# A change to a kernel

A Trainium2 kernel in raw Bass. Each change is traced through the code before it is run; then its result is given, and at the end why.

## The inputs

From the reference program:

~~~python
kernel_name = 'mk_hybrid_d1_jaxref_r8_76cd62'
~~~

The reference program's inputs, by name, type and shape:

~~~text
L0_attn_a_hidden_states: float32 [2, 1024, 512]
L0_attn_a_w_q_down: float32 [512, 192]
L0_attn_a_w_q_up_nope: float32 [192, 4096]
L0_attn_a_w_q_up_rope: float32 [192, 2048]
L0_attn_a_w_kv_down: float32 [512, 64]
L0_attn_a_w_k_rope: float32 [512, 64]
L0_attn_a_w_uk: float32 [4096, 64]
L0_attn_a_w_uv: float32 [4096, 64]
L0_attn_a_w_out: float32 [4096, 512]
L0_attn_b_Wq: float32 [512, 512]
L0_attn_b_Wkv: float32 [512, 256]
L0_attn_b_Wo: float32 [512, 512]
L0_attn_b_bo: float32 [512]
L0_ffn_Wq: float32 [64, 512]
L0_ffn_Wr: float32 [48, 64]
L0_ffn_aux_keys: float32 [128, 64]
L0_ffn_aux_values: float32 [128, 512]
L0_ffn_Wvd: float32 [32, 512]
L0_ffn_Wvu: float32 [512, 32]
L0_ffn_Wu1: float32 [128, 512]
L0_ffn_bu1: float32 [128]
L0_ffn_Wu2: float32 [1, 128]
L0_ffn_bu2: float32 [1]
L0_ffn_gate_w1: float32 []
L0_ffn_gate_bias: float32 []
L0_ffn_log_rel: float32 [128]
~~~

## The kernel

This version passes the check below. Parts that the changes do not touch are left out, as marked.

~~~python
from contextlib import ExitStack
import numpy as np
import concourse.bass as bass
from concourse import mybir
F32 = mybir.dt.float32
BF16 = mybir.dt.bfloat16
ALU = mybir.AluOpType
ACT = mybir.ActivationFunctionType
AX = mybir.AxisListType.X
P = 128
D = 512
KD = D // P
NB = 2
S = 1024
T = NB * S
NT = T // P
TB = S // P
EPS = 1e-5
NEG = -1e30
H = 32
QL = 192
QC = QL // 2
KVL = 64
DN = 128
DR = 64
# ... lines 26 to 28 left out
G = 8
HD = 16
REP = H // G
BOT, RDIM, NSLOT, VB = 64, 48, 128, 32
UH = D // 4
RING_P = 4
LAG = 3
def groups_of(t):
    return [(0, t + 1)] if t < 4 else [(0, 4), (4, t + 1)]
class Shape:
    def __init__(self, heads, tiles_per_chunk, on_act):
        self.heads, self.tpc = heads, tiles_per_chunk
        self.units = [(b, t, h) for b in range(NB) for t in range(TB) for h in range(heads)]
        self.nu = len(self.units)
        self.chunks_per_batch = TB // tiles_per_chunk
        self.nchunk = NB * self.chunks_per_batch
        self.groups = []
        for u, (b, t, h) in enumerate(self.units):
            for j0, j1 in groups_of(t):
                self.groups.append((u, j0, j1, on_act(len(self.groups), u, j0, j1)))
        self.first_group = [next(n for n, g in enumerate(self.groups) if g[0] == u) for u in range(self.nu)]
        self.first_group.append(len(self.groups))
        assert len(self.groups) % 2 == 0
    def chunk_of(self, u):
        b, t, _ = self.units[u]
        return b * self.chunks_per_batch + t // self.tpc
    def last_unit(self, k):
        return (k + 1) * self.tpc * self.heads - 1
    def evacuated(self, n_groups, by_act):
        turn = sum(g[3] == by_act for g in self.groups)
        if n_groups < 0:
            return self.evacuated(n_groups + len(self.groups), by_act) - turn
        return sum(g[3] == by_act for g in self.groups[:n_groups])
def build(nc, io):
    top = ExitStack()
    with top:
        def keep(name, shape, dt=F32):
            return top.enter_context(nc.sbuf_tensor(name, shape, dt))
        X = keep("X", [P, NT, D])
        ident = keep("ident", [P, P])
        ident_b = keep("ident_b", [P, P], BF16)
        causal_b = keep("causal_b", [P, P], BF16)
        consts = dict(X=X, ident=ident, ident_b=ident_b, causal_b=causal_b)
        with ExitStack() as latent:
            kt = {n: latent.enter_context(nc.sbuf_tensor(n, s, F32)) for n, s in (
# ... lines 74 to 81 left out
        with ExitStack() as grouped:
            vtok = grouped.enter_context(nc.sbuf_tensor("vtok", [P, NB * G, TB, HD], F32))
            scratch = (nc.dram_tensor("query_parts", (3, D, T), BF16).ap(),
                       nc.dram_tensor("key_parts", (3, NB * G, HD, S), BF16).ap())
# ... lines 86 to 88 left out
def scope(nc, ctx, tag):
    def sb(name, shape, dt=F32):
        return ctx.enter_context(nc.sbuf_tensor(f"{tag}_{name}", shape, dt))
    def ps(name, shape, dt=F32):
        return ctx.enter_context(nc.psum_tensor(f"{tag}_{name}", shape, dt))
    held = []
    def clear():
        nc.clear_and_free_semaphores(held)
        nc.all_engine_barrier()
    ctx.callback(clear)
    def sem(name):
        held.append(nc.alloc_semaphore(f"{tag}_{name}"))
        return held[-1]
    return sb, ps, sem
class Norm:
    def __init__(self, nc, ctx, tag, X, ident):
        sb, ps, sem = scope(nc, ctx, tag)
        self.X, self.ident = X, ident
# ... lines 107 to 153 left out
def latent_inputs(nc, io, consts, kt):
    X, ident = consts["X"], consts["ident"]
    with ExitStack() as ctx:
        sb, ps, sem = scope(nc, ctx, "li")
# ... lines 158 to 170 left out
        w_loaded = sem("w_loaded")
# ... lines 172 to 180 left out
        block = ctx.enter_context(nc.Block())
        @block.sync
        def _(sp):
            for c in range(4):
                sp.dma_start(X[:, 4 * c:4 * c + 4, :], x_in[:, 4 * c:4 * c + 4, :]).then_inc(x_loaded[c], 16)
            sp.dma_start(cosk[:], io["cos_tok"]).then_inc(table_loaded, 16)
            sp.dma_start(sink[:], io["sin_tok"]).then_inc(table_loaded, 16)
        @block.gpsimd
        def _(pool):
            pool.dma_start(ident[:], io["identity"]).then_inc(const_loaded, 16)
            pool.dma_start(maskf[:], io["causal"]).then_inc(const_loaded, 16)
            pool.dma_start(wqd[:], io["w_q_down"].rearrange("(k p) n -> p k n", p=P)).then_inc(w_loaded, 16)
            pool.dma_start(wkv[:, :, 0:DR], io["w_k_rope"].rearrange("(k p) n -> p k n", p=P)).then_inc(w_loaded, 16)
            pool.dma_start(wkv[:, :, DR:P], io["w_kv_down"].rearrange("(k p) n -> p k n", p=P)).then_inc(w_loaded, 16)
            pool.wait_ge(const_loaded, 32)
            pool.tensor_copy(consts["ident_b"][:], ident[:]).then_inc(consts_cast, 1)
            pool.tensor_copy(consts["causal_b"][:], maskf[:]).then_inc(consts_cast, 1)
        @block.vector
        def _(dve):
# ... lines 200 to 214 left out
            for half, op in ((0, ALU.subtract), (1, ALU.add)):
                dve.wait_ge(prod_ready, 2 + 2 * half)
                to = ktok[:, :, 0:DR].rearrange("p t (q h i) -> p t q h i", q=2, h=2)[:, :, :, half, :]
                a, b = (tmp[:, 2 * half + n].rearrange("p t (q i) -> p t q i", q=2) for n in range(2))
                for q in range(2):
                    last = dve.tensor_tensor(to[:, :, q, :], a[:, :, q, :], b[:, :, q, :], op)
# ... lines 221 to 228 left out
        def _(act):
# ... lines 230 to 251 left out
        def _(pe):
# ... lines 253 to 292 left out
def attention_loop(nc, consts, shape, tag, turns, side):
    X, ident = consts["X"], consts["ident"]
    sh = shape
    NU, NGR, NK = sh.nu, len(sh.groups), sh.nchunk
    CW = sh.tpc * P
    M = P // sh.heads
    with ExitStack() as ctx:
        sb, ps, sem = scope(nc, ctx, tag)
        prob = sb("prob", [P, RING_P, S])
# ... lines 302 to 308 left out
        misc = ps("misc", [P, 2, 512])
        scores_ready = sem("scores_ready")
# ... lines 311 to 314 left out
        prob_ready = sem("prob_ready")
# ... lines 316 to 318 left out
        pv_ready = sem("pv_ready")
        head_out_ready = sem("head_out_ready")
        proj_ready = sem("proj_ready")
        x_added = sem("x_added")
        side.allocate(sb, sem, misc, scores_ready, pv_ready, proj_ready)
        items = list(side.items)
        for k in range(NK):
            at = sh.last_unit(k) + LAG + 1
            items.append((at % NU, "pv", k if at < NU else k - NK))
            for n in range(sh.tpc):
                at = sh.last_unit(k) + LAG + 2 + n
                items.append((at % NU, "proj", k * sh.tpc + n if at < NU else (k - NK) * sh.tpc + n))
        items.sort(key=lambda x: x[0])
# ... lines 332 to 338 left out
        def last_in_bank(item, first, last, draining=False):
            at = len(items) if draining else place(item)
# ... lines 341 to 357 left out
        def run(engine, step, drain):
            for s in range(NU):
                step(0, s, True, False)
            with engine.Fori(1, turns - 1) as i:
                for s in range(NU):
                    step(i, s, False, False)
            for s in range(NU):
                step(turns - 1, s, False, True)
            drain(turns)
        block = ctx.enter_context(nc.Block())
        @block.tensor
        def _(pe):
            side.tensor_setup(pe)
            def scores(i, s, first):
                b, t, h = sh.units[s]
                side.tensor_scores_wait(pe, i, s)
                if not (first and s < 2):
                    pe.wait_ge(exp_done, i * NU + s - 1)
                n = (t + 1) * P
                for c0 in range(0, n, 512):
                    c1 = min(c0 + 512, n)
                    lhsT, rhs = side.score_operands(b, t, h, c0, c1)
                    pe.matmul(score[:, s % 2, c0:c1], lhsT, rhs, start=True, stop=(c1 < n))
                pe.matmul(score[:, s % 2, n - P:n], consts["ident_b"][:], consts["causal_b"][:],
                          start=False, stop=True).then_inc(scores_ready, 1)
            def transposes(i, u):
                uu = u % NU
                pe.wait_ge(prob_ready, i * NU + u + 1)
                for g in range(sh.first_group[uu], sh.first_group[uu + 1]):
                    _, j0, j1, _ = sh.groups[g]
# ... lines 388 to 396 left out
            def pv(i, k, bank):
# ... lines 398 to 404 left out
                for j in range(jn):
                    q0 = max(0, j - c * sh.tpc) * P
                    for h in range(sh.heads):
                        last = pe.matmul(misc[h * M:(h + 1) * M, bank, q0:CW], side.value_operand(b, j, h),
                                         probT[:, kk % 2, h, j, q0:CW], start=(j == 0), stop=(j == jn - 1),
                                         skip_group_check=True)
# ... lines 411 to 446 left out
        def read_out(eng, copy, i, u, by_act):
            uu = u % NU
            k = sh.chunk_of(uu)
            _, t, h = sh.units[uu]
            for g in range(sh.first_group[uu], sh.first_group[uu + 1]):
                _, j0, j1, act_has = sh.groups[g]
# ... lines 453 to 459 left out
                q0 = (t % sh.tpc) * P
# ... lines 461 to 463 left out
        def _(dve):
# ... lines 465 to 467 left out
            def step(i, s, first, last):
# ... lines 469 to 471 left out
                dve.reduce_max(negmax[:, s % RING_P:s % RING_P + 1], score[:, s % 2, 0:n], AX,
                               negate=True).then_inc(negmax_ready, 1)
# ... lines 474 to 487 left out
            def add(i, item):
                n = item[2]
                tile = X[:, n % NT, :]
                dve.wait_ge(proj_ready, i * NT + n + 1)
                if not (isinstance(i, int) and i * NT + n == 0):
                    dve.wait_ge(x_added, i * NT + n)
                bank = place(item) % 2
                dve.tensor_tensor(tile, tile, misc[:, bank, :], ALU.add).then_inc(x_added, 1)
# ... lines 496 to 506 left out
            run(dve, step, drain)
        @block.scalar
        def _(act):
            side.scalar_setup(act)
            def head_copy(i, item):
                k = item[2]
                bank = place(item) % 2
                act.wait_ge(pv_ready, i * NK + k + 1)
                if not (isinstance(i, int) and i == 0 and k < 2):
                    act.wait_ge(proj_ready, i * NT + (k - 1) * sh.tpc)
                act.copy(head_out[:, k % 2, :], misc[:, bank, 0:CW]).then_inc(head_out_ready, 1)
# ... lines 518 to 545 left out
            run(act, step, drain)
        @block.gpsimd
        def _(pool):
            side.gpsimd_setup(pool)
            def normalise(i, u):
# ... lines 551 to 555 left out
                pool.tensor_scalar(prob[:, r, 0:n], prob[:, r, 0:n], rinv[:, r:r + 1], 1.0,
                                   ALU.mult, ALU.mult).then_inc(prob_ready, 1)
# ... lines 558 to 568 left out
        def _(sp):
            side.loads(sp, turns)
class LatentSide:
    for_next = ("nopeT", "fold_q", "rope0", "lat0")
    items = [(1, "rope", 2), (2, "lat", 2), (3, "rope", 3), (4, "lat", 3), (9, "fold_v", 0),
             (9, "nopeT", 0), (10, "nopeT", 1), (16, "fold_q", 0),
             (18, "rope0", 0), (20, "lat0", 0), (22, "rope0", 1), (24, "lat0", 1)]
    def __init__(self, nc, io, consts, kt):
        self.nc, self.io, self.consts, self.kt = nc, io, consts, kt
    def allocate(self, sb, sem, misc, scores_ready, pv_ready, proj_ready):
        self.misc, self.scores_ready = misc, scores_ready
        self.proj_ready = proj_ready
# ... lines 581 to 588 left out
        self.out_w = sb("out_w", [P, D])
# ... lines 590 to 615 left out
    def loads(self, sp, turns):
        io = self.io
        def load_n(pair):
            sp.dma_start(self.w_nope[:], io["w_q_up_nope"].rearrange("(k p) n -> p k n", p=QC)
                         [:, :, bass.ds(pair * 2 * DN, 2 * DN)]).then_inc(self.n_loaded, 16)
            sp.dma_start(self.wuk[:], io["w_uk"][bass.ds(pair * 2 * DN, 2 * DN), :]
                         .rearrange("(h p) r -> p h r", p=P)).then_inc(self.n_loaded, 16)
        def load_r(pair):
# ... lines 624 to 626 left out
            for h in range(2):
                for f in range(2):
                    for q in range(2):
                        sp.dma_start(dst[:, :, h, q, f, :], src[:, :, h, f, q, :]).then_inc(self.r_loaded, 16)
# ... lines 631 to 637 left out
        sp.dma_start(self.cosq[:], io["cos_rows"]).then_inc(self.tables, 16)
        sp.dma_start(self.sinq[:], io["sin_rows"]).then_inc(self.tables, 16)
        load_v(0)
        with sp.Fori(0, turns - 1) as i:
            sp.wait_ge(self.fold_q_ready, i + 1)
            load_n(i + 1)
            sp.wait_ge(self.rope_ready, 4 * i + 4)
            load_r(i + 1)
            sp.wait_ge(self.fold_v_ready, i + 1)
            load_v(i + 1)
    def tensor_setup(self, pe):
        pass
    def vector_setup(self, dve):
        pass
    def scalar_setup(self, act):
        pass
    def gpsimd_setup(self, pool):
        pass
    def gpsimd_step(self, pool, i, s, first, last):
        pass
    def tensor_scores_wait(self, pe, i, s):
        if s % 8 == 0:
            pe.wait_ge(self.q_rope_done, 8 * i + 2 * (s // 8) + 2)
            pe.wait_ge(self.q_lat_done, 8 * i + 2 * (s // 8) + 2)
    def score_operands(self, b, t, h, c0, c1):
        keys = self.kt["k_rl"] if h == 0 else self.kt["k_lr"]
        return self.q[:, h, b * S + t * P:b * S + (t + 1) * P], keys[:, b * S + c0:b * S + c1]
    def tensor_pv_wait(self, pe, i, k):
        pass
    def value_operand(self, b, j, h):
        return self.kt["ktok"][:, b * TB + j, DR:P]
    def tensor_proj_wait(self, pe, i, n):
        if n == 0:
            pe.wait_ge(self.out_w_ready, i + 1)
    def tensor_item(self, pe, i, what, c, bank):
        misc = self.misc
        if what == "nopeT":
            pe.wait_ge(self.n_loaded, 32 * (i + 1) + 32)
            for k in range(2):
                last = pe.transpose(misc[:, bank, k * QC:(k + 1) * QC], self.w_nope[:, k, c * DN:(c + 1) * DN],
                                    self.consts["ident"][0:QC, 0:QC])
            last.then_inc(self.nopeT_ready, 1)
        elif what == "fold_q":
            pe.wait_ge(self.nopeT_read, 2 * (i + 1) + 2)
            for k in range(2):
                for h in range(2):
                    at = k * P + (1 - h) * KVL
                    last = pe.matmul(misc[0:QC, bank, at:at + KVL], self.nopeT[:, h, k, :], self.wuk[:, h, :],
                                     start=True, stop=True)
            last.then_inc(self.fold_q_ready, 1)
        elif what == "fold_v":
            pe.wait_ge(self.v_loaded, 32 * i + 32)
            for h in range(2):
                last = pe.matmul(misc[h * KVL:(h + 1) * KVL, bank, :], self.wuv[:, h, :], self.wo[:, h, :],
                                 start=True, stop=True, skip_group_check=True)
            last.then_inc(self.fold_v_ready, 1)
        else:
            pair, c = self.chunk(i, what, c)
            rope = what.startswith("rope")
# ... lines 697 to 701 left out
            for k in range(2):
                last = pe.matmul(misc[:, bank, :], w[:, k, :], self.kt["cq"][:, k, c * 512:(c + 1) * 512],
                                 start=(k == 0), stop=(k == 1))
            last.then_inc(self.rope_ready if rope else self.lat_ready, 1)
    def vector_item(self, dve, i, what, c, bank):
        if not what.startswith("rope"):
            return
        pair, c = self.chunk(i, what, c)
        n = pair * 4 + c
        first = isinstance(n, int) and n == 0
        if first:
            dve.wait_ge(self.tables, 32)
        else:
            dve.wait_ge(self.q_rope_done, 2 * n)
        dve.wait_ge(self.rope_ready, n + 1)
        cc = c % 2
        dve.tensor_tensor(self.cosine[:], self.misc[:, bank, :], self.cosq[:, cc * 512:(cc + 1) * 512], ALU.mult)\
           .then_inc(self.cosine_ready, 1)
        dve.stream_shuffle(self.partner[:], self.misc[:, bank, :], [(r + 16) % 32 for r in range(32)])\
           .then_inc(self.partner_ready, 1)
    def gpsimd_item(self, pool, i, what, c):
        if not what.startswith("rope"):
            return
        pair, c = self.chunk(i, what, c)
        n = pair * 4 + c
        cc = c % 2
        pool.wait_ge(self.partner_ready, n + 1)
        if isinstance(n, int) and n == 0:
            pool.wait_ge(self.tables, 32)
        pool.tensor_tensor(self.partner[:], self.partner[:], self.sinq[:, cc * 512:(cc + 1) * 512], ALU.mult)\
            .then_inc(self.sine_done, 1)
        pool.wait_ge(self.sine_done, n + 1)
        pool.wait_ge(self.cosine_ready, n + 1)
        self.wait_q_free(pool, pair, c)
        for h in range(2):
            rows = slice(h * DR, (h + 1) * DR)
            pool.tensor_tensor(self.q[rows, h, c * 512:(c + 1) * 512], self.cosine[rows, :], self.partner[rows, :],
                               ALU.add).then_inc(self.q_rope_done, 1)
        pool.wait_ge(self.q_rope_done, 2 * n + 2)
    def wait_q_free(self, eng, pair, c):
        if not (isinstance(pair, int) and pair == 0):
            eng.wait_ge(self.scores_ready, pair * 32 - 32 + 16 * (c // 2) + 16)
    def scalar_item(self, act, i, what, c, bank):
        misc = self.misc
        if what == "nopeT":
            n = (i + 1) * 2 + c
            act.wait_ge(self.nopeT_ready, n + 1)
            if not (isinstance(i, int) and i == -1):
                act.wait_ge(self.fold_q_ready, i + 1)
            act.copy(self.nopeT[:, c].rearrange("p k n -> p (k n)"), misc[:, bank, 0:2 * QC]).then_inc(
                self.nopeT_read, 1)
        elif what == "fold_q":
            act.wait_ge(self.fold_q_ready, i + 2)
            if not (isinstance(i, int) and i == -1):
                act.wait_ge(self.lat_ready, 4 * i + 4)
            act.copy(self.w_lat[:], misc[0:QC, bank, 0:2 * P].rearrange("p (k n) -> p k n", k=2)).then_inc(
                self.w_lat_ready, 1)
        elif what == "fold_v":
            act.wait_ge(self.fold_v_ready, i + 1)
            if not (isinstance(i, int) and i == 0):
                act.wait_ge(self.proj_ready, i * NT)
            act.copy(self.out_w[:], misc[:, bank, :]).then_inc(self.out_w_ready, 1)
        elif what.startswith("lat"):
            pair, c = self.chunk(i, what, c)
            n = pair * 4 + c
            act.wait_ge(self.lat_ready, n + 1)
            self.wait_q_free(act, pair, c)
            for h in range(2):
                rows = slice((1 - h) * KVL, (2 - h) * KVL)
                act.mul(self.q[rows, h, c * 512:(c + 1) * 512], misc[rows, bank, :], SCALE_A)\
                    .then_inc(self.q_lat_done, 1)
# ... lines 773 to 860 stand in the diff
        sb, ps, sem = scope(nc, ctx, "gi")
        norm = Norm(nc, ctx, "gi", consts["X"], consts["ident"])
        wq = sb("wq", [P, KD, D])
        wk = sb("wk", [P, KD, P])
        wv = sb("wv", [P, KD, P])
        bo = sb("bo", [P, D])
        parts = sb("parts", [P, 2, 3, 512], BF16)
        rest = sb("rest", [P, 2, 512])
        pv = ps("pv", [P, 2, 512])
        pq = ps("pq", [P, 4, 512])
        w_loaded, v_ready, v_read = sem("w_loaded"), sem("v_ready"), sem("v_read")
        q_ready, high_ready, rest_ready, mid_ready, low_ready = (
            sem("q_ready"), sem("high_ready"), sem("rest_ready"), sem("mid_ready"), sem("low_ready"))
        stored = [sem("stored_even"), sem("stored_odd")]
        bias_added = sem("bias_added")
        NQ = 5 * 4
        block = ctx.enter_context(nc.Block())
        @block.sync
        def _(sp):
            sp.dma_start(wq[:], io["b_Wq"].rearrange("(k p) n -> p k n", p=P)).then_inc(w_loaded, 16)
            wkv = io["b_Wkv"].rearrange("(k p) (g two d) -> p k g two d", p=P, two=2, d=HD)
            for k in range(KD):
                for n, w in enumerate((wk, wv)):
                    sp.dma_start(w[:, k, :].rearrange("p (g d) -> p g d", d=HD), wkv[:, k, :, n, :])\
                        .then_inc(w_loaded, 16)
            sp.dma_start(bo[:], io["b_bo"].partition_broadcast(P)).then_inc(w_loaded, 16)
            for n in range(NQ):
                c, m = divmod(n, 5)
                sp.wait_ge(low_ready, n + 1)
                cols = slice(c * 512, (c + 1) * 512)
                b, part = divmod(c, 2)
                for s in range(3):
                    dst = q3[s, m * P:(m + 1) * P, cols] if m < 4 else (
                        k3[s].rearrange("(g b) d t -> b g d t", b=NB)[b, :, :, part * 512:(part + 1) * 512])
                    sp.dma_start(dst, parts[:, n % 2, s]).then_inc(stored[n % 2], 16)
            for s in stored:
                sp.wait_ge(s, 48 * (NQ // 2))
        @block.vector
        def _(dve):
            norm.vector_stats(dve)
            def split(n):
                dve.wait_ge(high_ready, n + 1)
                if n >= 2:
                    dve.wait_ge(low_ready, n - 1)
                dve.scalar_tensor_tensor(rest[:, n % 2], pq[:, n % 4], 0.25 if n % 5 < 4 else 1.0,
                                         parts[:, n % 2, 0], ALU.mult, ALU.subtract).then_inc(rest_ready, 1)
            def values(t):
                dve.wait_ge(v_ready, t + 1)
                to = vtok[:].rearrange("p (g b) t d -> p b t g d", b=NB)[:, t // TB, t % TB]
                dve.tensor_copy(to, pv[:, t % 2, 0:P].rearrange("p (g d) -> p g d", d=HD)).then_inc(v_read, 1)
            dve.wait_ge(w_loaded, 160)
            for t in range(NT):
                norm.vector_h(dve, t)
                if t >= 2:
                    values(t - 2)
                if t % 4 == 1 and t > 4:
                    for m in range(5):
                        split((t // 4 - 1) * 5 + m)
            values(NT - 2)
            values(NT - 1)
            for m in range(5):
                split(15 + m)
            for t in range(NT):
                dve.wait_ge(norm.s_h, NT)
                dve.tensor_tensor(consts["X"][:, t, :], consts["X"][:, t, :], bo[:], ALU.add).then_inc(bias_added, 1)
        @block.scalar
        def _(act):
# ... lines 928 to 933 left out
            def mid(n):
                act.wait_ge(rest_ready, n + 1)
                act.copy(parts[:, n % 2, 1], rest[:, n % 2]).then_inc(mid_ready, 1)
# ... lines 937 to 946 left out
        @block.gpsimd
        def _(pool):
            for n in range(NQ):
                pool.wait_ge(mid_ready, n + 1)
                pool.tensor_tensor(parts[:, n % 2, 2], rest[:, n % 2], parts[:, n % 2, 1],
                                   ALU.subtract).then_inc(low_ready, 1)
        @block.tensor
        def _(pe):
            def values(t):
                pe.wait_ge(norm.s_hT, t + 1)
                if t >= 2:
                    pe.wait_ge(v_read, t - 1)
                for k in range(KD):
                    last = pe.matmul(pv[:, t % 2, 0:P], norm.hT[:, k, t * P:(t + 1) * P], wv[:, k, :],
                                     start=(k == 0), stop=(k == KD - 1))
                last.then_inc(v_ready, 1)
            def project(c):
                for m in range(5):
                    n = 5 * c + m
                    if n >= 4:
                        pe.wait_ge(rest_ready, n - 3)
                    for k in range(KD):
                        w = wq[:, k, m * P:(m + 1) * P] if m < 4 else wk[:, k, :]
                        last = pe.matmul(pq[:, n % 4, :], w, norm.hT[:, k, c * 512:(c + 1) * 512],
                                         start=(k == 0), stop=(k == KD - 1))
                    last.then_inc(q_ready, 1)
            pe.wait_ge(w_loaded, 160)
            for t in range(NT):
                norm.tensor_transpose(pe, t)
                if t >= 1:
                    values(t - 1)
                if t % 4 == 1 and t > 4:
                    project(t // 4 - 1)
            values(NT - 1)
            project(3)
def memory_weights(nc, io, consts, mem):
    ident = consts["ident"]
    with ExitStack() as ctx:
        sb, ps, sem = scope(nc, ctx, "mw")
# ... lines 986 to 995 left out
        bank = ps("bank", [P, 2, 512])
        loaded, made, read = sem("loaded"), sem("made"), sem("read")
        block = ctx.enter_context(nc.Block())
        NLOAD = 14
        @block.sync
        def _(sp):
            for to, of in ((raw["Wq"][:], io["f_Wq"]), (raw["Wr"][:], io["f_Wr"]), (raw["keys"][:], io["f_aux_keys"]),
                           (raw["vals"][:], io["f_aux_values"]), (raw["Wvd"][:], io["f_Wvd"]),
                           (raw["Wvu"][:], io["f_Wvu"].rearrange("(k p) v -> p k v", p=P)), (raw["Wu1"][:], io["f_Wu1"]),
                           (mem["logit_bias"][:, 0:P], io["f_log_rel"].partition_broadcast(P)),
                           (mem["logit_bias"][:, P:2 * P], io["f_log_rel"].partition_broadcast(P)),
                           (mem["logit_bias"][:, 2 * P:], io["f_bu1"].partition_broadcast(P)),
                           (mem["u2"][:], io["f_Wu2"].rearrange("a n -> (a n)").partition_broadcast(P)),
                           (mem["bu2"][:], io["f_bu2"].partition_broadcast(P)),
                           (mem["gw1"][:], io["f_gate_w1"].partition_broadcast(P)),
                           (mem["gbias"][:], io["f_gate_bias"].partition_broadcast(P))):
                sp.dma_start(to, of).then_inc(loaded, 16)
        def turned(dst, of, rows):
            return lambda pe, b: pe.transpose(bank[0:of.shape[-1], b, dst:dst + rows], of, ident[0:rows, 0:rows])
        def product(out, lhsT, rhs_, start=True, stop=True):
            return lambda pe, b: pe.matmul(out(b), lhsT, rhs_, start=start, stop=stop)
# ... lines 1017 to 1047 left out
        def _(pe):
            pe.wait_ge(loaded, 16 * NLOAD)
            for n, (mms, _) in enumerate(stages):
                before = max(needs.get(n, 0), n - 2)
                if n >= 2:
                    pe.wait_ge(read, reads[before])
                for mm in mms:
                    last = mm(pe, n % 2)
                last.then_inc(made, 1)
        @block.vector
        def _(dve):
            for n, (_, outs) in enumerate(stages):
                dve.wait_ge(made, n + 1)
                for dst, src, scale in outs:
                    dve.tensor_scalar(dst, src(n % 2), scale, None, ALU.mult).then_inc(read, 1)
def memory_block(nc, io, consts, mem, tag, out):
    X, ident = consts["X"], consts["ident"]
    with ExitStack() as ctx:
        sb, ps, sem = scope(nc, ctx, tag)
# ... lines 1067 to 1094 left out
        block = ctx.enter_context(nc.Block())
        @block.vector
        def _(dve):
# ... lines 1098 to 1107 left out
            dve.tensor_scalar(u, v3, 1.0, None, ALU.add).then_inc(ln_in, 1)
            link(dve.tensor_tensor(shift, norm.mv[:, :, 0], norm.rstd[:], ALU.mult))
            link(dve.tensor_scalar(shift, shift, -1.0, None, ALU.mult))
            dve.tensor_scalar(gain[:], norm.rstd[:], 1.0, None, ALU.add).then_inc(gain_ready, 1)
# ... lines 1112 to 1122 left out
            dve.reduce_sum(mean[:, 0:1], lv, AX).then_inc(mean_in, 1)
            def read_logits(t):
                dve.wait_ge(lg_ready, t + 1)
                dve.tensor_tensor(logits[:, t, :], plog[:, t % 2, 0:3 * P], mem["logit_bias"][:],
                                  ALU.add).then_inc(lg_read, 1)
# ... lines 1128 to 1191 left out
        def _(act):
# ... lines 1193 to 1195 left out
            def weights(c):
                for t in range(4 * c, 4 * c + 4):
                    act.wait_ge(nm_ready, c + 1)
                    if c >= 2:
                        act.wait_ge(wT_ready, c - 1)
                    act.activation(weight[:, c % 2, t % 4, :], chosen[:, c % 2, t % 4, :], ACT.Exp,
                                   bias=negmax[:, t:t + 1], accum_out=wsum[:, t:t + 1]).then_inc(w_ready, 1)
# ... lines 1203 to 1221 left out
        def _(pool):
            pool.memset(ones[:], 1.0 / T).then_inc(ones_ready, 1)
            pool.wait_ge(gain_ready, 1)
            for t in range(NT):
                pool.wait_ge(norm.s_h, t + 1)
                pool.tensor_scalar(X[:, t, :], X[:, t, :], gain[:, t:t + 1], small[:, 23, t:t + 1],
                                   ALU.mult, ALU.add).then_inc(normed_added, 1)
        @block.tensor
        def _(pe):
# ... lines 1231 to 1264 left out
        def _(sp):
            if out is not None:
                o = out.rearrange("b (t p) d -> p (b t) d", p=P)
                for c in range(4):
                    sp.wait_ge(x_ready, 4 * c + 4)
                    sp.dma_start(o[:, 4 * c:4 * c + 4, :], X[:, 4 * c:4 * c + 4, :]).then_inc(stored, 16)
                sp.wait_ge(stored, 64)
# ... lines 1272 to 1279 left out
def _tables():
# ... lines 1281 to 1289 left out
    def rows(low, high):
# ... lines 1291 to 1295 left out
def kernel(**inputs):
# ... lines 1297 to 1301 left out
    arrays, io = {}, {}
    given = {short: _np.atleast_1d(_np.ascontiguousarray(inputs[name])) for name, short in _NAMES.items()}
    for short, a in {**given, **_tables()}.items():
        arrays[f"in_{short}"] = a
        io[short] = nc.dram_tensor(f"in_{short}", a.shape, _mybir.dt.from_np(a.dtype), kind="ExternalInput").ap()
    io["out"] = nc.dram_tensor("out_dram", (NB, S, D), _mybir.dt.float32, kind="ExternalOutput").ap()
# ... lines 1308 to 1310 left out
~~~

## The check

Each version is built for the chip and then run in the instruction-level simulator with its race detector on. The run must end, and the outputs must be finite and agree with the reference within bounds. A version can fail by a data race, a semaphore race, a deadlock, NaN or inf, wrong values, a read of memory that it has not written, or a refusal by the build. The simulator fills memory that was never written with NaN and refuses most reads of bytes that still belong to an earlier tile.

## Change 1, to the kernel above

~~~diff
--- before.py
+++ after.py
@@ -773,88 +773,313 @@
 def latent_attention(nc, io, consts, kt):
     shape = Shape(2, 4, lambda n, u, j0, j1: n % 2 == 1)
     attention_loop(nc, consts, shape, "la", PAIRS, LatentSide(nc, io, consts, kt))
-class GroupedSide:
-    for_next = ()
-    items = []
-    def __init__(self, nc, io, consts, vtok, scratch):
-        self.nc, self.io, self.consts, self.vtok, self.scratch = nc, io, consts, vtok, scratch
-    def allocate(self, sb, sem, misc, scores_ready, pv_ready, proj_ready):
-        self.scores_ready, self.pv_ready, self.proj_ready = scores_ready, pv_ready, proj_ready
-        self.q = sb("q", [96, NB, REP, S], BF16)
-        self.k = sb("k", [96, NB, S], BF16)
-        self.v = sb("v", [P, NT, 32])
-        self.out_w = sb("out_w", [P, D])
-        self.qk_loaded = [sem("qk_loaded0"), sem("qk_loaded1")]
-        self.w_loaded, self.zeroed, self.v_ready = sem("w_loaded"), sem("zeroed"), sem("v_ready")
-    def loads(self, sp, turns):
-        q3, k3 = self.scratch
-        def load_qk(g, b):
-            for n, (qp, kp) in enumerate(((0, 0), (0, 1), (0, 2), (1, 0), (1, 1), (2, 0))):
-                rows = slice(n * HD, (n + 1) * HD)
+class Grouped:
+    CW = 512
+    CT = CW // P
+    LAGQ = 2
+    RING_Q = 4
+MAXIMA = [(t, h, half) for t in range(TB) for h in range(REP) for half in range(1 if t < 4 else 2)]
+QUADS = [(c, j) for c in range(S // Grouped.CW) for j in range(Grouped.CT * (c + 1))]
+def maxima_at(z):
+    bounds = [len(MAXIMA) * x // 9 for x in range(10)]
+    return range(bounds[z], bounds[z + 1]) if z < 9 else range(0)
+def grouped_attention(nc, io, consts, vtok, scratch):
+    X, ident_b, causal_b = consts["X"], consts["ident_b"], consts["causal_b"]
+    q3, k3 = scratch
+    g = Grouped
+    NQ, NM, CT, CW = len(QUADS), len(MAXIMA), g.CT, g.CW
+    NP2 = NQ * REP
+    RB = 3
+    assert NM % 2 == 0 and NP2 % RB == 0 and NQ % g.RING_Q == 0
+    with ExitStack() as ctx:
+        sb, ps, sem = scope(nc, ctx, "ga")
+        q1, q2 = (sb(f"q{n}", [99, NB, REP, S], BF16) for n in (1, 2))
+        k1, k2 = (sb(f"k{n}", [99, NB, S], BF16) for n in (1, 2))
+        v = sb("v", [P, NB, TB, 32])
+        out_w = sb("out_w", [P, NB, D])
+        prob = sb("prob", [P, g.RING_Q, REP, CW])
+        mx = sb("mx", [P, REP, TB])
+        mx_far = sb("mx_far", [P, REP, TB // 2])
+        neg_rest = sb("neg_rest", [P, REP * TB])
+        neg_parts = sb("neg_parts", [P, 3, REP * TB], BF16)
+        neg_rows = sb("neg_rows", [3 * REP * TB, P], BF16)
+        sums = sb("sums", [P, CW])
+        inverse = sb("inverse", [P, CW])
+        heads = sb("heads", [P, 2, CW])
+        share = sb("share", [P, 2, D])
+        s1 = ps("s1", [P, 2, 512])
+        s2 = ps("s2", [P, RB, 512])
+        ov = ps("ov", [P, 2, 512])
+        op = ps("op", [P, 512])
+        loaded1, loaded2, w_loaded = ([sem(f"{n}{b}") for b in range(NB)] for n in ("loaded1_", "loaded2_", "w_loaded"))
+        zeroed, v_ready = sem("zeroed"), sem("v_ready")
+        s1_ready, s1_read, mx_step = sem("s1_ready"), sem("s1_read"), sem("mx_step")
+        neg_turned, neg_copied, neg_placed = sem("neg_turned"), sem("neg_copied"), sem("neg_placed")
+        s2_ready, prob_ready, pv_done = sem("s2_ready"), sem("prob_ready"), sem("pv_done")
+        sums_ready, inverse_ready, heads_ready = sem("sums_ready"), sem("inverse_ready"), sem("heads_ready")
+        proj_ready, share_ready, x_added = sem("proj_ready"), sem("share_ready"), sem("x_added")
+        def run(engine, body):
+            body(0, True, False)
+            with engine.Fori(1, G - 1) as i:
+                body(i, False, False)
+            body(G - 1, False, True)
+        def projections_at(z):
+            if 3 <= z < 3 + CT:
+                return 1, z - 3
+            if 7 <= z < 7 + CT:
+                return 0, z - 7
+            return None
+        block = ctx.enter_context(nc.Block())
+        @block.sync
+        def _(sp):
+            def load(q, k, i, b, landed):
                 cols = slice(b * S, (b + 1) * S)
-                sp.dma_start(self.q[rows, b], q3[qp, bass.ds(g * REP * HD, REP * HD), cols]
-                             .rearrange("(h d) t -> d h t", d=HD)).then_inc(self.qk_loaded[b], 16)
-                sp.dma_start(self.k[rows, b], k3[kp, bass.ds(b * G + g, 1)].rearrange("a d t -> (a d) t"))\
-                    .then_inc(self.qk_loaded[b], 16)
-        def load_w(g):
-            for h in range(REP):
-                sp.dma_start(self.out_w[32 * h:32 * h + HD, :],
-                             self.io["b_Wo"][bass.ds(g * REP * HD + h * HD, HD), :]).then_inc(self.w_loaded, 16)
-        load_qk(0, 0)
-        load_qk(0, 1)
-        sp.wait_ge(self.zeroed, 2)
-        load_w(0)
-        with sp.Fori(1, turns) as i:
-            sp.wait_ge(self.scores_ready, (i - 1) * 64 + 32)
-            load_qk(i, 0)
-            sp.wait_ge(self.scores_ready, i * 64)
-            load_qk(i, 1)
-            sp.wait_ge(self.proj_ready, i * NT)
-            load_w(i)
-    def tensor_setup(self, pe):
-        pass
-    def vector_setup(self, dve):
-        pass
-    def scalar_setup(self, act):
-        pass
-    def copy_values(self, pool, g, b):
-        pool.tensor_copy(self.v[:, b * TB:(b + 1) * TB, 0:HD],
-                         self.vtok[:, bass.ds(b * G + g, 1)].rearrange("p a t d -> p (a t) d")).then_inc(self.v_ready, 1)
-    def gpsimd_setup(self, pool):
-        pool.memset(self.out_w[:], 0.0).then_inc(self.zeroed, 1)
-        pool.memset(self.v[:], 0.0).then_inc(self.zeroed, 1)
-        pool.wait_ge(self.zeroed, 2)
-        self.copy_values(pool, 0, 0)
-    def gpsimd_step(self, pool, i, s, first, last):
-        if s == 8:
-            if not first:
-                pool.wait_ge(self.pv_ready, i * 8)
-            self.copy_values(pool, i, 1)
-        if s == 40 and not last:
-            pool.wait_ge(self.pv_ready, i * 8 + 4)
-            self.copy_values(pool, i + 1, 0)
-    def tensor_scores_wait(self, pe, i, s):
-        if s % 32 == 0:
-            pe.wait_ge(self.qk_loaded[s // 32], 192 * i + 192)
-    def score_operands(self, b, t, h, c0, c1):
-        return self.q[:, b, h, t * P:(t + 1) * P], self.k[:, b, c0:c1]
-    def tensor_pv_wait(self, pe, i, k):
-        if k in (0, 4):
-            pe.wait_ge(self.v_ready, 2 * i + 1 + k // 4)
-    def value_operand(self, b, j, h):
-        return self.v[:, b * TB + j, :]
-    def tensor_proj_wait(self, pe, i, n):
-        if n == 0:
-            pe.wait_ge(self.w_loaded, 64 * i + 64)
-    def vector_item(self, dve, i, what, c, bank):
-        pass
-    def gpsimd_item(self, pool, i, what, c):
-        pass
-    def scalar_item(self, act, i, what, c, bank):
-        pass
-def grouped_attention(nc, io, consts, vtok, scratch):
-    shape = Shape(REP, 2, lambda n, u, j0, j1: n % 4 != 0)
-    attention_loop(nc, consts, shape, "ga", G, GroupedSide(nc, io, consts, vtok, scratch))
+                for n, (qp, kp) in enumerate(((0, 0), (0, 1), (0, 2), (1, 0), (1, 1), (2, 0))):
+                    rows = slice(n * HD, (n + 1) * HD)
+                    sp.dma_start(q[rows, b], q3[qp, bass.ds(i * REP * HD, REP * HD), cols]
+                                 .rearrange("(h d) t -> d h t", d=HD)).then_inc(landed, 16)
+                    sp.dma_start(k[rows, b], k3[kp, bass.ds(b * G + i, 1)].rearrange("a d t -> (a d) t"))\
+                        .then_inc(landed, 16)
+            def load_w(i, b):
+                for h in range(REP):
+                    sp.dma_start(out_w[32 * h:32 * h + HD, b, :],
+                                 io["b_Wo"][bass.ds((i * REP + h) * HD, HD), :]).then_inc(w_loaded[b], 16)
+            load(q1, k1, 0, 0, loaded1[0])
+            load(q1, k1, 0, 1, loaded1[1])
+            load(q2, k2, 0, 0, loaded2[0])
+            load(q2, k2, 0, 1, loaded2[1])
+            sp.wait_ge(zeroed, 3)
+            load_w(0, 0)
+            load_w(0, 1)
+            with sp.Fori(0, G - 1) as i:
+                for b in range(NB):
+                    sp.wait_ge(s1_ready, 2 * NM * i + NM * (b + 1))
+                    load(q1, k1, i + 1, b, loaded1[b])
+                for b in range(NB):
+                    sp.wait_ge(s2_ready, 2 * NP2 * i + NP2 * (b + 1))
+                    load(q2, k2, i + 1, b, loaded2[b])
+                    sp.wait_ge(proj_ready, NT * i + TB * (b + 1))
+                    load_w(i + 1, b)
+        @block.gpsimd
+        def _(pool):
+            def values(i, b):
+                pool.tensor_copy(v[:, b, :, 0:HD], vtok[:, bass.ds(b * G + i, 1)]
+                                 .rearrange("p a t d -> p (a t) d")).then_inc(v_ready, 1)
+            pool.memset(out_w[:], 0.0).then_inc(zeroed, 1)
+            pool.wait_ge(zeroed, 1)
+            pool.memset(v[:], 1.0).then_inc(zeroed, 1)
+            pool.wait_ge(zeroed, 2)
+            pool.memset(k2[96:99], 1.0).then_inc(zeroed, 1)
+            pool.wait_ge(zeroed, 3)
+            values(0, 0)
+            def add_share(i, b, back, tile):
+                x = (4 * i + 2 * b - back) * CT + tile
+                bb, c = (b, 0) if back == 0 else (1 - b, 1)
+                at = bb * TB + c * CT + tile
+                pool.wait_ge(share_ready, x + 1)
+                if not (isinstance(x, int) and x == 0):
+                    pool.wait_ge(x_added, x)
+                pool.tensor_tensor(X[:, at, :], X[:, at, :], share[:, tile % 2, :], ALU.add).then_inc(x_added, 1)
+            def body(i, first, last):
+                for b in range(NB):
+                    for z in range(NQ):
+                        at = projections_at(z)
+                        if at and not (first and b == 0 and at[0] == 1):
+                            add_share(i, b, *at)
+                        if z == 4 and not (last and b == 1):
+                            if not (first and b == 0):
+                                pool.wait_ge(pv_done, (2 * i + b) * NQ)
+                            values(i + b, 1 - b)
+            run(pool, body)
+            for tile in range(CT):
+                add_share(G, 0, 1, tile)
+        @block.vector
+        def _(dve):
+            def maximum(n, p, b):
+                t, h, half = MAXIMA[p]
+                to = mx_far[:, h, t - 4:t - 3] if half else mx[:, h, t:t + 1]
+                cols = min(512, (t + 1) * P) if not half else (t - 3) * P
+                dve.wait_ge(s1_ready, n * NM + p + 1)
+                dve.reduce_max(to, s1[:, p % 2, 0:cols], AX).then_inc(s1_read, 1)
+            def negate(n):
+                flat = mx[:].rearrange("p h t -> p (h t)")
+                dve.wait_ge(s1_read, n * (NM + 1) + NM)
+                dve.tensor_tensor(mx[:, :, 4:8], mx[:, :, 4:8], mx_far[:], ALU.max).then_inc(s1_read, 1)
+                dve.wait_ge(s1_read, (n + 1) * (NM + 1))
+                dve.tensor_scalar(neg_parts[:, 0], flat, -1.0, None, ALU.mult).then_inc(mx_step, 1)
+                dve.wait_ge(mx_step, 4 * n + 1)
+                dve.scalar_tensor_tensor(neg_rest[:], flat, -1.0, neg_parts[:, 0], ALU.mult, ALU.subtract)\
+                   .then_inc(mx_step, 1)
+                dve.wait_ge(mx_step, 4 * n + 2)
+                dve.tensor_copy(neg_parts[:, 1], neg_rest[:]).then_inc(mx_step, 1)
+                dve.wait_ge(mx_step, 4 * n + 3)
+                dve.tensor_tensor(neg_parts[:, 2], neg_rest[:], neg_parts[:, 1], ALU.subtract).then_inc(mx_step, 1)
+            def divide_chunk(i, b, back):
+                c = back
+                k = 4 * i + 2 * b - back
+                dve.wait_ge(pv_done, (2 * i + b) * NQ + (CT if back == 0 else 0))
+                if not (isinstance(k, int) and k == 0):
+                    dve.wait_ge(heads_ready, k)
+                dve.stream_shuffle(sums[:], ov[:, c, :], [16 + r % 16 for r in range(32)]).then_inc(sums_ready, 1)
+                dve.wait_ge(sums_ready, k + 1)
+                dve.reciprocal(inverse[:], sums[:]).then_inc(inverse_ready, 1)
+                dve.wait_ge(inverse_ready, k + 1)
+                if not (isinstance(k, int) and k < 2):
+                    dve.wait_ge(proj_ready, (k - 1) * CT)
+                dve.tensor_tensor(heads[:, c, :], ov[:, c, :], inverse[:], ALU.mult).then_inc(heads_ready, 1)
+            for p in range(NM):
+                maximum(0, p, 0)
+            negate(0)
+            def body(i, first, last):
+                for b in range(NB):
+                    n = 2 * i + b
+                    for z in range(NQ):
+                        if not (last and b == 1):
+                            for p in maxima_at(z):
+                                if p == 0:
+                                    dve.wait_ge(neg_turned, n + 1)
+                                maximum(n + 1, p, 1 - b)
+                            if z == 9:
+                                negate(n + 1)
+                        if z == 2 and not (first and b == 0):
+                            divide_chunk(i, b, 1)
+                        if z == 6:
+                            divide_chunk(i, b, 0)
+            run(dve, body)
+            divide_chunk(G, 0, 1)
+        @block.scalar
+        def _(act):
+            def weights(i, b, z):
+                c, j = QUADS[z]
+                q0 = max(0, j - CT * c) * P
+                n = 2 * i + b
+                if not (isinstance(n, int) and n == 0 and z < g.RING_Q):
+                    act.wait_ge(pv_done, n * NQ + z - g.RING_Q + 1)
+                for h in range(REP):
+                    p = z * REP + h
+                    act.wait_ge(s2_ready, n * NP2 + p + 1)
+                    act.activation(prob[:, z % g.RING_Q, h, q0:CW], s2[:, p % RB, q0:CW], ACT.Exp)\
+                       .then_inc(prob_ready, 1)
+            def copy_share(i, b, back, tile):
+                x = (4 * i + 2 * b - back) * CT + tile
+                act.wait_ge(proj_ready, x + 1)
+                if not (isinstance(x, int) and x < 2):
+                    act.wait_ge(x_added, x - 1)
+                act.copy(share[:, tile % 2, :], op[:]).then_inc(share_ready, 1)
+            def place_maxima(n, b):
+                act.wait_ge(neg_turned, n + 1)
+                if not (isinstance(n, int) and n == 0):
+                    act.wait_ge(neg_placed, 48 * n)
+                act.copy(neg_rows[:], s1[0:3 * REP * TB, 0, 0:P // 2].bitcast(BF16)).then_inc(neg_copied, 1)
+                act.wait_ge(neg_copied, n + 1)
+                if not (isinstance(n, int) and n < 2):
+                    act.wait_ge(s2_ready, (n - 1) * NP2)
+                for s in range(3):
+                    act.dma_start(q2[96 + s:97 + s, b].rearrange("a h (t n) -> a (h t) n", n=P),
+                                  neg_rows[s * REP * TB:(s + 1) * REP * TB, :]).then_inc(neg_placed, 16)
+            place_maxima(0, 0)
+            def body(i, first, last):
+                for b in range(NB):
+                    for z in range(NQ):
+                        weights(i, b, z)
+                        at = projections_at(z)
+                        if at and not (first and b == 0 and at[0] == 1):
+                            copy_share(i, b, *at)
+                        if z == 10 and not (last and b == 1):
+                            place_maxima(2 * i + b + 1, 1 - b)
+            run(act, body)
+            for tile in range(CT):
+                copy_share(G, 0, 1, tile)
+        @block.tensor
+        def _(pe):
+            def scores_for_maximum(n, p, b):
+                t, h, half = MAXIMA[p]
+                if not (isinstance(n, int) and n == 0 and p < 2):
+                    pe.wait_ge(s1_read, n * (NM + 1) + p - 1)
+                if p == 0 and not (isinstance(n, int) and n == 0):
+                    pe.wait_ge(neg_copied, n)
+                c0, c1 = (512, (t + 1) * P) if half else (0, min(512, (t + 1) * P))
+                diagonal = c1 == (t + 1) * P
+                last = pe.matmul(s1[:, p % 2, 0:c1 - c0], q1[0:96, b, h, t * P:(t + 1) * P], k1[0:96, b, c0:c1],
+                                 start=True, stop=not diagonal)
+                if diagonal:
+                    last = pe.matmul(s1[:, p % 2, c1 - c0 - P:c1 - c0], ident_b[:], causal_b[:],
+                                     start=False, stop=True)
+                last.then_inc(s1_ready, 1)
+            def turn_maxima(n):
+                pe.wait_ge(mx_step, 4 * n + 4)
+                pe.transpose(s1[0:3 * REP * TB, 0, 0:P // 2].bitcast(BF16),
+                             neg_parts[:].rearrange("p s x -> p (s x)"), ident_b[:]).then_inc(neg_turned, 1)
+            def scores(i, b, z, h):
+                c, j = QUADS[z]
+                q0 = max(0, j - CT * c) * P
+                n, p = 2 * i + b, z * REP + h
+                if p == 0:
+                    pe.wait_ge(loaded2[b], 192 * (i + 1))
+                    pe.wait_ge(neg_placed, 48 * (n + 1))
+                if not (isinstance(n, int) and n == 0 and p < RB):
+                    pe.wait_ge(prob_ready, n * NP2 + p - RB + 1)
+                diagonal = j >= CT * c
+                last = pe.matmul(s2[:, p % RB, q0:CW], k2[:, b, j * P:(j + 1) * P],
+                                 q2[:, b, h, c * CW + q0:(c + 1) * CW], start=True, stop=not diagonal)
+                if diagonal:
+                    last = pe.matmul(s2[:, p % RB, q0:q0 + P], causal_b[:], ident_b[:], start=False, stop=True)
+                last.then_inc(s2_ready, 1)
+            def product(i, b, z):
+                c, j = QUADS[z]
+                q0 = max(0, j - CT * c) * P
+                n = 2 * i + b
+                pe.wait_ge(prob_ready, n * NP2 + (z + 1) * REP)
+                if z == 0:
+                    pe.wait_ge(v_ready, n + 1)
+                if j == 0 and not (isinstance(n, int) and n == 0):
+                    pe.wait_ge(heads_ready, 2 * n + c - 1)
+                for h in range(REP):
+                    last = pe.matmul(ov[32 * h:32 * h + 32, c, q0:CW], v[:, b, j, :],
+                                     prob[:, z % g.RING_Q, h, q0:CW], start=(j == 0), stop=(j == CT * (c + 1) - 1),
+                                     skip_group_check=True)
+                last.then_inc(pv_done, 1)
+            def project(i, b, back, tile):
+                k = 4 * i + 2 * b - back
+                x = k * CT + tile
+                bb, c = (b, 0) if back == 0 else (1 - b, 1)
+                if tile == 0:
+                    pe.wait_ge(heads_ready, k + 1)
+                    if c == 0:
+                        pe.wait_ge(w_loaded[bb], 64 * (i + 1))
+                if not (isinstance(x, int) and x == 0):
+                    pe.wait_ge(share_ready, x)
+                pe.matmul(op[:], heads[:, c, tile * P:(tile + 1) * P], out_w[:, bb, :], start=True, stop=True)\
+                  .then_inc(proj_ready, 1)
+            pe.wait_ge(loaded1[0], 192)
+            for p in range(NM):
+                scores_for_maximum(0, p, 0)
+            turn_maxima(0)
+            def body(i, first, last):
+                for b in range(NB):
+                    n = 2 * i + b
+                    for z in range(NQ):
+                        ahead = list(maxima_at(z)) if not (last and b == 1) else []
+                        for h in range(REP):
+                            scores(i, b, z, h)
+                            for p in ahead[len(ahead) * h // REP:len(ahead) * (h + 1) // REP]:
+                                if p == 0:
+                                    pe.wait_ge(loaded1[1 - b], 192 * (i + b + 1))
+                                scores_for_maximum(n + 1, p, 1 - b)
+                        if z == 10 and not (last and b == 1):
+                            turn_maxima(n + 1)
+                        if z >= g.LAGQ:
+                            product(i, b, z - g.LAGQ)
+                        elif not (first and b == 0):
+                            product(i if b else i - 1, 1 - b, z - g.LAGQ + NQ)
+                        at = projections_at(z)
+                        if at and not (first and b == 0 and at[0] == 1):
+                            project(i, b, *at)
+            run(pe, body)
+            for z in range(g.LAGQ):
+                product(G - 1, 1, z - g.LAGQ + NQ)
+            for tile in range(CT):
+                project(G, 0, 1, tile)
 def grouped_inputs(nc, io, consts, vtok, scratch):
     q3, k3 = scratch
     with ExitStack() as ctx:
~~~

### Trace

1. Inventory of the hunk. `GroupedSide` and its use of `attention_loop` go away.
   - New constants: `Grouped`, `MAXIMA`, `QUADS`, `maxima_at`.
   - New SBUF tiles: `q1,q2,k1,k2` (99 rows), `v`, `out_w`, `prob`, `mx`, `mx_far`, `neg_*`, `sums`, `inverse`, `heads`, `share`.
   - PSUM: `s1` (2 banks), `s2` (3), `ov` (2), `op` (1).
   - New semaphores, and new programs for sync, gpsimd, vector, scalar and tensor.

2. Sizes. `MAXIMA` has 4·4·1 + 4·4·2 = 48 entries, so NM=48. `QUADS` has 4 + 8 = 12, so NQ=12 and NP2=48. The asserts (48%2, 48%3, 12%4) hold. PSUM is 2+3+2+1 = 8 banks, exactly the total. SBUF: X 32 KiB, `prob` 32, q1 and q2 32, k1 and k2 8, vtok 8, the rest about 30 KiB, which is far from 208 KiB.

3. `s1` ring. PE for (n,p) waits `s1_read` ≥ 49n+p-1. The vector engine posts 48 reads and one merge per unit. For p=5, n=0 the wait is 4, meaning read 3 of bank 1 is done. For p=0, n=1 the wait is 48, so all reads of unit 0 are done. `neg_copied` ≥ n additionally protects bank 0 from the scalar copy. `turn_maxima` writes bank 0 only after `mx_step` ≥ 4n+4, behind every read. This ring is ordered.

4. Negation chain. `mx_step` waits 4n+1, 4n+2 and 4n+3 order the dependent vector operations. The next `maximum(n+1, 0)` waits `neg_turned` ≥ n+1, so neither `mx` nor `neg_parts` is overwritten early. The transpose takes [128,96] bf16 to [96,128] bf16 in bank 0, with unit step and even length; the Trainium skill's PSUM page says each such element lands at its own address. Row s·32+h·8+t matches the destination view `a h (t n) -> a (h t) n`. Destination [1,32,128] and source [32,128] agree in element count; the untouched k3 store in `grouped_inputs` likewise pairs [8,16,512] with [128,512].

5. `q2` rows 96..98. `place_maxima` writes them after `s2_ready` ≥ (n-1)·48, when unit n-2, the last user of that `b`, is scored. PE waits `neg_placed` ≥ 48(n+1). Three DMAs of 16 give 48, and unit n+1's DMAs follow a wait for the full 48(n+1), so the counts are exact. Rows 0..95 come from sync and are disjoint.

6. `k2` rows 96..98. Who writes them before the first read? Only `pool.memset(k2[96:99], 1.0).then_inc(zeroed, 1)`, third on gpsimd. The reader is `pe.matmul(s2[:, p % RB, q0:CW], k2[:, b, j * P:(j + 1) * P], ...)`, which takes all 99 rows. Waits on PE before the very first one (i=0, b=0, z=0, h=0):
   - `loaded1[0]` ≥ 192, and `loaded1[1]` ≥ 192 only later in that z;
   - `s1_read` counts;
   - `mx_step` ≥ 4;
   - `loaded2[0]` ≥ 192 and `neg_placed` ≥ 48.
   No `zeroed` wait appears on PE.

7. Could one of those carry the memset transitively? `loaded2[0]` comes from DMAs that sync issues before `sp.wait_ge(zeroed, 3)`, so they say nothing about gpsimd. `neg_placed` comes from scalar DMAs behind `neg_turned` (PE) and `neg_copied` (scalar). `mx_step` and `s1_read` come from vector, which waits only on `s1_ready` from PE. None of these engines has waited on gpsimd by then.
   The first gpsimd-derived wait on PE is `pe.wait_ge(v_ready, n + 1)` in `product(0,0,0)`. With `LAGQ = 2` it is called at z=2, after the four `scores` calls of z=0, 1 and 2. So twelve matmuls read `k2[96:99, 0, 0:384]` with nothing ordering them after the memset. `w_loaded`, which does follow `zeroed`, is first waited on in `project` at z=7.

8. Does wall time hide it? The memsets are short and PE has 48 maxima to compute first, so the ones are probably in place. That is timing only: the Trainium skill's overview says engines run in parallel and synchronize only through semaphores. A race detector that follows semaphores sees a gpsimd write and a PE read of the same bytes unordered.

9. The other memset targets. `v` is covered by `v_ready`, because `values(0,0)` follows `pool.wait_ge(zeroed, 3)`. `out_w` is covered by sync's `zeroed` wait and then `w_loaded`. Only `k2` lacks a path.

10. `s2`, `prob` and `ov`. PE waits `prob_ready` ≥ 48n+p-2, the exp that read slot p-3. Scalar waits `pv_done` ≥ 12n+z-3, the product that read slot z-4. `ov` chunk c of unit n waits `heads_ready` ≥ 2n+c-1, the division of the same chunk in unit n-1. Vector reads c=0 after `pv_done` ≥ 12n+4 and c=1 after the full 12. Banks are not shared at those moments.

11. Projection. k=4i+2b-back, and x=4k+tile rises by one through z=3..10. `op` is protected by `share_ready` ≥ x, `share` by `x_added` ≥ x-1, `heads` by `proj_ready` ≥ 4(k-1). Rows 16..31 of each 32 hold about 1 in `heads` and 0 in `out_w`, so they add nothing.

12. Liveness and reloads. In trip i sync waits `s1_ready` 96i+48(b+1), then `s2_ready` and `proj_ready` 16i+8(b+1). The last, for b=1, is met at z=6 of the next trip's first batch, before `w_loaded[1]` is needed. At z=10, `negate` (vector, z=9), `turn_maxima` (PE) and `place_maxima` (scalar) run in dependency order. The last trip skips the look-ahead on all engines, and the tails agree: two products, one division, four shares. No cycle is found.

13. Weighing. Counts, rings and space all close. The single open place is the ones in `k2[96:99]`: a gpsimd write read by PE with no semaphore path, present on every schedule from the first score matmul. If PE came early the ones would also not be written yet, but the gpsimd queue starts with only three memsets. The forecast is a data race on `k2`.

Verdict before the run: it fails with a data race (chance of passing: 10 in 100).

### Result

The version failed with a data race.

~~~text
RaceCondition: Single-core race (core 0)
READ(ga_k2) without proper synchronization with prior op WRITE(ga_k2) which is Pool instruction #756, but this READ is only synchronized with Pool instructions through #753.
Prior Instruction I-6590 :  PL Memset wait:S[ga_zeroed]>=2 out=[dt.bfloat16@ga_k2_set+196608:[[2048, 3], [1, 2048]]] mode=Const constant=16256  update:S[ga_zeroed]++1
Current Instruction I-9108 :  PE Matmult wait:S[ga_neg_placed]>=48 out=[dt.float32@ga_s2_set:[[1536, 128], [1, 512]]] in=[dt.bfloat16@ga_q2_set:[[8192, 99], [1, 512]], dt.bfloat16@ga_k2_set:[[2048, 99], [1, 128]]] start_tensor_calc=True stop_tensor_calc=False tile_size=(128, 128) tile_position=(0, 0) 
~~~

## Trying a fix

Steps 6 and 7 of the trace found this fault. Pool instruction #756 is the memset of `k2[96:99]`, shown waiting for `S[ga_zeroed]>=2`; the PE Matmult I-9108 reads 99 rows of `ga_k2` after `S[ga_neg_placed]>=48`, while its known Pool progress ends at #753. PE needs its own wait for the third `zeroed` increment.

~~~diff
--- before.py
+++ after.py
@@ -1056,4 +1056,5 @@
                 scores_for_maximum(0, p, 0)
             turn_maxima(0)
+            pe.wait_ge(zeroed, 3)
             def body(i, first, last):
                 for b in range(NB):
~~~

PE now passes `zeroed` at 3 before any `scores` call, so all later reads of the ones in `k2` follow the memset. The three increments come from memsets that wait for nothing on PE, and `zeroed` never rises again, so no deadlock or semaphore race should arise. The sync queue reloads only rows 0 to 95. The remaining risk is a second fault later in the rings, loop counts or values, which this first race stopped the run from reaching. Chance of passing: 88 in 100.

The patched version passed the check.

The run confirms that the race on `k2` is gone and that the check finds no further fault; the patched version was not run on a chip. The patch cures the fault: the wait after `turn_maxima(0)` orders the first score matmul behind the ones, and the 48 maxima of the first unit still need nothing from Pool. No overlap that the change set up is given up, and the printed code shows no second place to mend.

## Why change 1 failed

The deciding rule, from the Trainium skill's overview, is that engines are ordered only through semaphores. Before the change the score operands had no constant rows: DMAs filled all 96, and `qk_loaded` covered them. The memset tiles `v` and `out_w` reached PE through `v_ready` and `w_loaded`.

The overview calls unsynced access a real hazard, so a chip could read rows not yet set to one. The 48 maxima ahead of the read likely hide it; not run.

The trace in hindsight. The forecast was right, and steps 6 and 7 decided it. The twelve calls and columns 0:384 recount correctly.

Step 12 is false in "The last trip skips the look-ahead on all engines": the code says `not (last and b == 1)`, so batch 0 of the last trip still looks ahead to batch 1, and only batch 1 skips. That does not touch the race.

To carry over. When a change widens a matmul operand with constant rows set by another engine, trace a semaphore path from that memset to the first matmul that reads those rows. Waits for the DMAs that fill the other rows cover it only if those DMAs were themselves issued after a wait or an explicit drain that covers the memset, as the DMAs into `out_w` are here.
